# A change to a kernel

A Trainium2 kernel in raw Bass. Each change is traced through the code before it is run; then its result is given, and at the end why.

## The inputs

The reference program's inputs, by name, type and shape:

~~~text
L0_attn_x: float32 [1, 2048, 128]
L0_attn_W1: float32 [128, 512]
L0_attn_b1: float32 [512]
L0_attn_W2: float32 [128, 128]
L0_attn_b2: float32 [128]
L0_attn_gamma: float32 [128]
L0_attn_beta: float32 [128]
L0_ffn_w_gate: float32 [352, 128]
L0_ffn_w_up: float32 [352, 128]
L0_ffn_w_down: float32 [128, 352]
~~~

## The kernel

This version passes the check below.

~~~python
from contextlib import ExitStack
import concourse.bass as bass
from concourse import mybir
F32 = mybir.dt.float32
BF16 = mybir.dt.bfloat16
U32 = mybir.dt.uint32
ALU = mybir.AluOpType
ACT = mybir.ActivationFunctionType
AX_X = mybir.AxisListType.X
P = 128
EPS = 1e-5
BLOCK = 16
FP4_MAX = 6.0
SCALE_MIN = 1e-12
JUST_BELOW = 1.0 - 2.0 ** -22
EXPONENT = 0x7F800000
Q_TERMS = (0, 0, 1, 1, 0, 2)
K_TERMS = (0, 1, 0, 1, 2, 0)
WIDTHS = (512, 512, 512, 256, 256)
class Count:
    def __init__(self):
        self.n = 0
    def next(self):
        self.n += 1
        return self.n
def build(nc, x, W1, b1, W2, b2, gamma, beta, w_gate, w_up, w_down, out):
    _, S, D = x.shape
    FF = w_gate.shape[0]
    HD = 8
    CH = 512
    NCH = S // CH
    KT = S // P
    TPC = CH // P
    SLOTS = 8
    M = 4
    FEAT = 3
    PARTS = 5
    TERMS = len(Q_TERMS)
    RING = 3
    SB = 3
    LAG = 2
    WARM_UP = 8
    KEEP_WARM = {"y": 5, "xqT": 33, "gate": 2, "hqT": 28, "down": 2}
    FT = [(0, P), (P, P), (2 * P, FF - 2 * P)]
    NBF = FF // BLOCK
    NBD = D // BLOCK
    assert D == P and len(FT) == 3 and sum(WIDTHS) == S
    x_v = x[0].rearrange("(t p) d -> p t d", p=P)
    out_v = out[0].rearrange("(t p) d -> p t d", p=P)
    Q0 = [sum(WIDTHS[:c]) for c in range(len(WIDTHS))]
    STEPS = [(c, g, i) for c, w in enumerate(WIDTHS) for g in range(M * w // CH) for i in range(KT)]
    BEGIN = [STEPS.index((c, 0, 0)) for c in range(len(WIDTHS))] + [len(STEPS)]
    M_ORDER = (0, 2, 1, 3)
    def ms(c, g):
        per = CH // WIDTHS[c]
        return M_ORDER[g * per:(g + 1) * per]
    AV = [6 + c % 2 for c in range(len(WIDTHS))]
    def spare_bank(at):
        return 13 - AV[STEPS[at - LAG][0]] if at >= LAG else 7
    PREP_AT = {0: ("k", 3), 1: ("v", 1), 3: ("v", 2), 5: ("v", 3), 8: ("u", 0), 10: ("q", 1), 12: ("u", 1),
               14: ("q", 2), 16: ("u", 2), 18: ("q", 3), 20: ("u", 3), 25: ("w2", 0), 29: ("gate", 0),
               33: ("up", 0), 38: ("down", 0)}
    PAIR_BASE = [67, 97, 131, 161, 195, 213, 231]
    PAIR_JOBS = {0: ("y", 0), 5: ("xqT", 0), 6: ("gate", 0), 7: ("gate", 1), 8: ("up", 0), 9: ("up", 1),
                 14: ("hqT", 0), 15: ("hqT", 1), 16: ("down", 0)}
    JOB_AT = {at: (kind, i, None) for at, (kind, i) in PREP_AT.items()}
    for p, base in enumerate(PAIR_BASE):
        JOB_AT |= {base + d: (kind, i, p) for d, (kind, i) in PAIR_JOBS.items()}
    JOBS = [JOB_AT[at] for at in sorted(JOB_AT)]
    JOB_BANK = [spare_bank(at) for at in sorted(JOB_AT)]
    job_no = {job: k for k, job in enumerate(JOBS)}
    ACT_JOBS = [k for k, (kind, i, p) in enumerate(JOBS)
                if kind in ("k", "q", "v", "u") or (kind == "gate" and p is not None)]
    VEC_JOBS = [k for k in range(len(JOBS)) if k not in ACT_JOBS]
    LAST = len(PAIR_BASE)
    assert 2 * (LAST + 1) == KT
    def pair_chunk(p):
        return max(c for c in range(len(WIDTHS)) if Q0[c] <= 2 * p * P)
    with ExitStack() as ctx:
        def sb(name, shape, dt=F32):
            return ctx.enter_context(nc.sbuf_tensor(name, shape, dt))
        def sem(name):
            return ctx.enter_context(nc.semaphore(name))
        ps = ctx.enter_context(nc.psum_tensor("ps", [P, 8, CH], F32))
        ident = sb("ident", [P, P])
        mean_mat = sb("mean_mat", [P, P])
        ones_row = sb("ones_row", [1, P])
        minus_half = sb("minus_half", [P, 1])
        eps_col = sb("eps_col", [P, 1])
        zeros = sb("zeros", [P, CH], BF16)
        table_probe = sb("table_probe", [P, 1])
        x_sb = sb("x_sb", [P, KT, D])
        w1_sb = sb("w1_sb", [D, 4 * D])
        w1_qk = sb("w1_qk", [D, 2, D])
        b1_col = sb("b1_col", [P, 3])
        BV = 3 * 32
        b1v_rows = sb("b1v_rows", [BV, D])
        b1v_resid = sb("b1v_resid", [BV, D])
        b1v_parts = sb("b1v_parts", [BV, 3, D], BF16)
        ones_bf16 = sb("ones_bf16", [BV, P], BF16)
        w2_sb = sb("w2_sb", [D, D])
        b2_row = sb("b2_row", [1, D])
        gamma_col = sb("gamma_col", [P, 1])
        beta_col = sb("beta_col", [P, 1])
        beta_mat = sb("beta_mat", [P, P])
        w2_gamma = sb("w2_gamma", [D, D])
        w2_centred = sb("w2_centred", [D, D])
        y_bias = sb("y_bias", [P, D])
        wgate_n = sb("wgate_n", [P, 3, D])
        wup_n = sb("wup_n", [P, 3, D])
        wdown_n = sb("wdown_n", [P, FF])
        wgate_t = sb("wgate_t", [D, FF])
        wup_t = sb("wup_t", [D, FF])
        wdown_t = sb("wdown_t", [P, 3, D])
        xT = sb("xT", [D, S])
        feat = sb("feat", [P, FEAT, CH])
        parts = sb("parts", [P, PARTS, 3, CH], BF16)
        uT = sb("uT", [P, S])
        v_sb = sb("v_sb", [P, 2, TPC * D])
        v_pad = sb("v_pad", [P, KT, M, D])
        k_stack = sb("k_stack", [P, SLOTS, S], BF16)
        q_stack = sb("q_stack", [P, SLOTS, S], BF16)
        attn = sb("attn", [P, RING, 2, 2, CH])
        zu = sb("zu", [P, CH])
        class Rows:
            def __init__(self, buffers):
                (self.stats, self.mv, self.ve, self.rstd, self.amax, self.scale, self.rscale, self.x1p,
                 self.x1, self.xn, self.magic, self.gate, self.hqT, self.x2) = buffers
        shapes = {"stats": [P, 6], "mv": [P, 3, 2], "ve": [P, 1], "rstd": [P, 3], "amax": [P, NBF],
                  "scale": [P, NBF], "rscale": [P, NBF], "x1p": [P, D], "x1": [P, D],
                  "xn": [P, FF], "magic": [P, FF], "gate": [P, FF], "hqT": [P, 3, P], "x2": [P, D]}
        ROWS = [Rows([sb(f"{name}_{k}", shape) for name, shape in shapes.items()]) for k in "ab"]
        xqT = sb("xqT", [D, 2, P])
        TAIL_SMALL, TAIL_GATE, TAIL_UP = (6, 7), (0, 4), (1, 5)
        x_loaded = [sem(f"x_loaded{c}") for c in range(NCH)]
        zeros_ready, ident_ready, consts_ready = sem("zeros_ready"), sem("ident_ready"), sem("consts_ready")
        b1k_loaded, b1_loaded = sem("b1k_loaded"), sem("b1_loaded")
        b1v_loaded, b1v_ready = sem("b1v_loaded"), sem("b1v_ready")
        w1_loaded, w_loaded, w1_qk_ready = sem("w1_loaded"), sem("w_loaded"), sem("w1_qk_ready")
        head_mm, head_act = sem("head_mm"), sem("head_act")
        split_done = sem("split_done")
        stack_zeroed, stack_zeroed_early = sem("stack_zeroed"), sem("stack_zeroed_early")
        v_zeroed, v_zeroed_early, v_padded = sem("v_zeroed"), sem("v_zeroed_early"), sem("v_padded")
        stacked = [[sem(f"stacked{n}_{go}") for go in range(3 if n < 5 else 1)] for n in range(2 * NCH)]
        scores_ready, attn_ready = sem("scores_ready"), sem("attn_ready")
        av_done, av_taken = sem("av_done"), sem("av_taken")
        job_made, job_by_act, job_by_vec = sem("job_made"), sem("job_by_act"), sem("job_by_vec")
        w2_ready, wq_ready = sem("w2_ready"), sem("wq_ready")
        vec_order, pool_order = sem("vec_order"), sem("pool_order")
        var_ready, rstd_ready = sem("var_ready"), sem("rstd_ready")
        xq_ready, hq_ready = sem("xq_ready"), sem("hq_ready")
        tail_y, tail_xqT, tail_xqT_copied = sem("tail_y"), sem("tail_xqT"), sem("tail_xqT_copied")
        tail_gate, tail_silu, tail_up = sem("tail_gate"), sem("tail_silu"), sem("tail_up")
        tail_hqT, tail_hqT_copied, tail_down = sem("tail_hqT"), sem("tail_hqT_copied"), sem("tail_down")
        x2_ready, out_written = sem("x2_ready"), [sem(f"out_written{k}") for k in "ab"]
        HEAD = [("xT", 0, 0), ("xT", 1, 1), ("k", 0, 2), ("q", 0, 3), ("xT", 2, 4), ("k", 1, 5), ("xT", 3, 7),
                ("v", 0, 6), ("k", 2, 7)]
        head_last = {job[2]: n for n, job in enumerate(HEAD)}
        head_no = {job[:2]: n for n, job in enumerate(HEAD)}
        SPLITS = [("k", 0), ("q", 0), ("k", 1), ("k", 2), ("k", 3), ("q", 1), ("q", 2), ("q", 3)]
        split_no = {job: n for n, job in enumerate(SPLITS)}
        W_LOADS = 9
        block = ctx.enter_context(nc.Block())
        GOES = (slice(0, None, 4), slice(2, None, 4), slice(1, None, 2))
        GO_OF = (0, 2, 1, 2)
        def stack(eng, n, go):
            kind, c = SPLITS[n]
            to, terms = (k_stack, K_TERMS) if kind == "k" else (q_stack, Q_TERMS)
            for part in range(3):
                eng.wait_ge(split_done, 3 * n + part + 1)
                for t in (t for t in range(TERMS) if terms[t] == part):
                    eng.dma_start(to[t::8, GOES[go], c * CH:(c + 1) * CH],
                                  parts[GOES[go], n % PARTS, part, :]).then_inc(stacked[n][go], 16)
        def stack_all(eng, n):
            kind, c = SPLITS[n]
            to, terms = (k_stack, K_TERMS) if kind == "k" else (q_stack, Q_TERMS)
            for part in range(3):
                eng.wait_ge(split_done, 3 * n + part + 1)
                for t in (t for t in range(TERMS) if terms[t] == part):
                    eng.dma_start(to[t::8, :, c * CH:(c + 1) * CH],
                                  parts[:, n % PARTS, part, :]).then_inc(stacked[n][0], 16)
        def wait_stack(eng, n, go=0):
            eng.wait_ge(stacked[n][go], 16 * TERMS)
        @block.sync
        def _(sp):
            sp.dma_start(x_sb[:, 0:TPC, :], x_v[:, 0:TPC, :]).then_inc(x_loaded[0], 16)
            sp.dma_start(w1_sb[:, :], W1).then_inc(w1_loaded, 16)
            for c in range(1, NCH):
                tiles = slice(c * TPC, (c + 1) * TPC)
                sp.dma_start(x_sb[:, tiles, :], x_v[:, tiles, :]).then_inc(x_loaded[c], 16)
            sp.wait_ge(zeros_ready, 2)
            for part in range(3):
                sp.dma_start(b1v_rows[32 * part:32 * part + 1, :],
                             b1[D:2 * D].rearrange("(a n) -> a n", a=1)).then_inc(b1v_loaded, 16)
            sp.wait_ge(stack_zeroed_early, 1)
            stack(sp, split_no[("k", 0)], 0)
            sp.wait_ge(stack_zeroed, 1)
            for c in range(1, NCH):
                stack(sp, split_no[("k", c)], 0)
            sp.wait_ge(stack_zeroed, 2)
            for go in (1, 2):
                for c in range(NCH):
                    stack(sp, split_no[("k", c)], go)
            sp.wait_ge(stack_zeroed, 3)
            for c in range(1, NCH):
                stack_all(sp, split_no[("q", c)])
            for n in range(KT):
                sp.wait_ge(x2_ready, n + 1)
                sp.dma_start(out_v[:, n, :], ROWS[n % 2].x2[:, :]).then_inc(out_written[n % 2], 16)
            for k in range(2):
                sp.wait_ge(out_written[k], 16 * (KT // 2))
        @block.gpsimd
        def _(pool):
            order = Count()
            def link(ins):
                ins.then_inc(pool_order, 1)
                pool.wait_ge(pool_order, order.next())
            link(pool.memset(ident[:, :], 0.0))
            pool.affine_select(out=ident[:, :], in_=ident[:, :], compare_op=ALU.not_equal, fill=1.0,
                               base=0, pattern=[[-1, P]], channel_multiplier=1).then_inc(ident_ready, 1)
            with nc.allow_non_contiguous_dma(reason="biases onto partitions"):
                for i in (2, 1):
                    col = b1[(i + 1) * D:(i + 2) * D].rearrange("(h s d a) -> h d s a", h=2, d=HD, a=1)
                    for half in range(2):
                        pool.dma_start(b1_col[half * 64:half * 64 + 64, i:i + 1], col[half]).then_inc(
                            b1k_loaded if i == 2 else b1_loaded, 16)
                pool.dma_start(b1_col[:, 0:1], b1[0:D].rearrange("(p a) -> p a", a=1)).then_inc(b1_loaded, 16)
            k_slots = k_stack[:, :, :].rearrange("p (a m) n -> p a m n", m=M)
            q_slots = q_stack[:, :, :].rearrange("p (a m) n -> p a m n", m=M)
            def zero(to):
                return pool.memset(to, 0.0)
            for a in range(2):
                done = zero(k_slots[:, a, 0, CH:S])
            done.then_inc(stack_zeroed, 1)
            pool.memset(ones_row[:, :], 1.0)
            pool.memset(mean_mat[:, :], 1.0 / D)
            pool.memset(minus_half[:, :], -0.5)
            pool.memset(eps_col[:, :], EPS)
            pool.memset(beta_mat[:, :], 1.0).then_inc(consts_ready, 1)
            pool.wait_ge(stack_zeroed_early, 2)
            stack(pool, split_no[("q", 0)], 0)
            def pad_v(c):
                if c == 0:
                    pool.wait_ge(v_zeroed_early, 1)
                    pool.wait_ge(head_act, head_no[("v", 0)] + 1)
                else:
                    pool.wait_ge(v_zeroed, c)
                    pool.wait_ge(job_by_act, ACT_JOBS.index(job_no[("v", c, None)]) + 1)
                for m in range(M):
                    src = v_sb[:, c % 2, :].rearrange("p (t j n) -> p t j n", t=TPC, j=4)
                    to = v_pad[:, c * TPC:(c + 1) * TPC, m, :].rearrange("p t (j n) -> p t j n", j=4)
                    cols = slice(m * HD, (m + 1) * HD)
                    last = pool.tensor_copy(to[:, :, :, cols], src[:, :, :, cols])
                last.then_inc(v_padded, 1)
            pad_v(0)
            zero(v_pad[:, TPC:2 * TPC, :, :]).then_inc(v_zeroed, 1)
            pad_v(1)
            zero(v_pad[:, 2 * TPC:3 * TPC, :, :]).then_inc(v_zeroed, 1)
            pad_v(2)
            zero(v_pad[:, 3 * TPC:4 * TPC, :, :]).then_inc(v_zeroed, 1)
            pad_v(3)
            for a in range(2):
                for m in range(1, M):
                    zero(q_slots[:, a, m, 0:CH])
                    done = zero(k_slots[:, a, m, :])
            done.then_inc(stack_zeroed, 1)
            pool.wait_ge(stack_zeroed, 2)
            for go in (1, 2):
                stack(pool, split_no[("q", 0)], go)
            for s in range(SLOTS):
                done = zero(q_stack[:, s, CH:S])
            done.then_inc(stack_zeroed, 1)
            loads = [(w2_sb[:, :], W2), (gamma_col[:, :], gamma.rearrange("(p a) -> p a", a=1)),
                     (beta_col[:, :], beta.rearrange("(p a) -> p a", a=1)),
                     (b2_row[:, :], b2.rearrange("(a n) -> a n", a=1))]
            for to, w in ((wgate_n, w_gate), (wup_n, w_up)):
                loads += [(to[:, 0:2, :], w[0:2 * P, :].rearrange("(t p) d -> p t d", p=P)),
                          (to[0:FT[2][1], 2, :], w[2 * P:FF, :])]
            loads.append((wdown_n[:, :], w_down))
            assert len(loads) == W_LOADS
            with nc.allow_non_contiguous_dma(reason="gamma and beta onto partitions"):
                for to, frm in loads:
                    pool.dma_start(to, frm).then_inc(w_loaded, 16)
            var_no = Count()
            for p in range(LAST + 1):
                for which in range(3):
                    for r in ROWS:
                        pool.wait_ge(var_ready, var_no.next())
                        link(pool.tensor_tensor(r.ve[:, :], r.mv[:, which, 1:2], eps_col[:, :], ALU.add))
                        pool.tensor_tensor(r.rstd[:, which:which + 1], r.ve[:, :], minus_half[:, :],
                                           ALU.pow).then_inc(rstd_ready, 1)
        @block.tensor
        def _(pe):
            def mm(to, lhsT, rhs, start=True, stop=True):
                return pe.matmul(to, lhsT, rhs, start=start, stop=stop, skip_group_check=True)
            def project(bank, kind, c):
                w = {"u": w1_sb[:, 0:D], "q": w1_qk[:, 0, :], "k": w1_qk[:, 1, :]}[kind]
                return mm(ps[:, bank, :], w, xT[:, c * CH:(c + 1) * CH])
            def project_v(bank, c):
                for i in range(TPC):
                    to = ps[:, bank, i * P:(i + 1) * P]
                    t = (c * TPC + i) * P
                    mm(to, xT[:, t:t + P], w1_sb[:, D:2 * D], start=(i == 0), stop=False)
                return mm(ps[:, bank, :], ones_bf16[:, :],
                          b1v_parts[:, 0:1, :].broadcast_to([BV, TPC, D]), start=False)
            pe.wait_ge(zeros_ready, 1)
            for _ in range(WARM_UP):
                mm(ps[:, 7, :], zeros[:, 0:P], zeros[:, :])
            pe.wait_ge(ident_ready, 1)
            before = {}
            for n, (kind, c, bank) in enumerate(HEAD):
                if bank in before:
                    pe.wait_ge(head_act, before[bank] + 1)
                before[bank] = n
                if kind == "xT":
                    pe.wait_ge(x_loaded[c], 16)
                    for i in range(TPC):
                        last = pe.transpose(ps[:, bank, i * P:(i + 1) * P], x_sb[:, c * TPC + i, :], ident[:, :])
                else:
                    pe.wait_ge(head_act, head_no[("xT", c)] + 1)
                    if (kind, c) == ("k", 0):
                        pe.wait_ge(w1_qk_ready, 1)
                    if kind == "v":
                        pe.wait_ge(b1v_ready, 1)
                        last = project_v(bank, c)
                    else:
                        last = project(bank, kind, c)
                last.then_inc(head_mm, 1)
            def wait_stacked(c, g, i):
                n_k, n_q = split_no[("k", i // TPC)], split_no[("q", Q0[c] // CH)]
                if c == 0:
                    for go in sorted({GO_OF[m] for m in ms(c, g)} - {GO_OF[m] for e in range(g) for m in ms(c, e)}):
                        if i % TPC == 0:
                            wait_stack(pe, n_k, go)
                        if i == 0:
                            wait_stack(pe, n_q, go)
                elif g == i == 0 and Q0[c] % CH == 0:
                    wait_stack(pe, n_q)
            def scores(at):
                c, g, i = STEPS[at]
                w = WIDTHS[c]
                wait_stacked(c, g, i)
                for a in range(2):
                    n = 2 * at + a
                    bank = 2 * (n % SB)
                    if n >= SB:
                        pe.wait_ge(attn_ready, n - SB + 1)
                    else:
                        pe.wait_ge(head_act, max(head_last[bank], head_last[bank + 1]) + 1)
                    for k, m in enumerate(ms(c, g)):
                        for half in range(2):
                            rows = slice(64 * half, 64 * half + 64)
                            last = mm(ps[:, bank + half, k * w:(k + 1) * w],
                                      k_stack[rows, M * a + m, i * P:(i + 1) * P],
                                      q_stack[rows, M * a + m, Q0[c]:Q0[c] + w])
                    last.then_inc(scores_ready, 1)
            def times_v(at):
                c, g, i = STEPS[at]
                w = WIDTHS[c]
                pe.wait_ge(attn_ready, 2 * (at + 1))
                if c == g == 0 and i % TPC == 0:
                    pe.wait_ge(v_padded, i // TPC + 1)
                if g == i == 0:
                    wait_spare(AV[c], at + LAG)
                for k, m in enumerate(ms(c, g)):
                    for a in range(2):
                        for half in range(2):
                            cols = slice(32 * (2 * half + a), 32 * (2 * half + a) + 32)
                            last = mm(ps[cols, AV[c], 0:w], v_pad[:, i, m, cols],
                                      attn[:, at % RING, a, half, k * w:(k + 1) * w],
                                      start=(m == M_ORDER[0] and i == 0), stop=(m == M_ORDER[-1] and i == KT - 1))
                last.then_inc(av_done, 1)
            def wait_job(k):
                if k in ACT_JOBS:
                    pe.wait_ge(job_by_act, ACT_JOBS.index(k) + 1)
                else:
                    pe.wait_ge(job_by_vec, VEC_JOBS.index(k) + 1)
            def wait_spare(bank, at):
                ks = [k for k, (a, b) in enumerate(zip(sorted(JOB_AT), JOB_BANK)) if b == bank and a < at]
                if ks:
                    wait_job(ks[-1])
                else:
                    pe.wait_ge(head_act, head_last[bank] + 1)
            def job(at):
                kind, i, p = JOB_AT[at]
                k = job_no[(kind, i, p)]
                bank = JOB_BANK[k]
                if k:
                    wait_job(k - 1)
                else:
                    pe.wait_ge(head_act, head_last[bank] + 1)
                if at >= BEGIN[1] + LAG:
                    pe.wait_ge(av_taken, STEPS[at - LAG][0])
                if p is not None:
                    last = behind(kind, i, p, bank)
                elif kind in ("u", "q", "k"):
                    last = project(bank, kind, i)
                elif kind == "v":
                    last = project_v(bank, i)
                elif kind == "w2":
                    pe.wait_ge(consts_ready, 1)
                    pe.wait_ge(w2_ready, 1)
                    mm(ps[:, bank, 0:D], mean_mat[:, :], w2_gamma[:, :])
                    mm(ps[:, bank, D:2 * D], beta_mat[:, :], w2_sb[:, :], stop=False)
                    last = mm(ps[:, bank, D:2 * D], ones_row[:, :], b2_row[:, :], start=False)
                elif kind == "down":
                    pe.wait_ge(wq_ready, 3)
                    for t, (f0, fn) in enumerate(FT):
                        last = pe.transpose(ps[0:fn, bank, t * P:(t + 1) * P], wdown_n[:, f0:f0 + fn], ident[:, :])
                else:
                    pe.wait_ge(wq_ready, 1 if kind == "gate" else 2)
                    src = wgate_n if kind == "gate" else wup_n
                    for t, (f0, fn) in enumerate(FT):
                        last = pe.transpose(ps[:, bank, f0:f0 + fn], src[0:fn, t, :], ident[0:fn, 0:fn])
                last.then_inc(job_made, 1)
            def y_of(tile, small, off):
                c = pair_chunk(tile // 2)
                z = zu[:, tile * P - Q0[c]:(tile + 1) * P - Q0[c]]
                pe.transpose(ps[:, small, off:off + P], z, ident[:, :])
                return mm(ps[:, small, off + P:off + 2 * P], z, w2_centred[:, :])
            def hqT_of(r, bank):
                for t, (f0, fn) in enumerate(FT):
                    last = pe.transpose(ps[0:fn, bank, t * P:(t + 1) * P], r.xn[:, f0:f0 + fn], ident[:, :])
                return last
            def down_of(r, small, off):
                for t, (f0, fn) in enumerate(FT):
                    last = mm(ps[:, small, off:off + D], r.hqT[0:fn, t, :], wdown_t[0:fn, t, :],
                              start=(t == 0), stop=(t == 2))
                return last
            def behind(kind, i, p, bank):
                if kind == "y":
                    y_of(2 * p, bank, 0)
                    return y_of(2 * p + 1, bank, 2 * P)
                if kind == "xqT":
                    pe.wait_ge(xq_ready, 2 * p + 2)
                    pe.transpose(ps[:, bank, 0:P], ROWS[0].xn[:, 0:D], ident[:, :])
                    return pe.transpose(ps[:, bank, P:2 * P], ROWS[1].xn[:, 0:D], ident[:, :])
                if kind == "gate":
                    return mm(ps[:, bank, 0:FF], xqT[:, i, :], wgate_t[:, :])
                if kind == "up":
                    return mm(ps[:, bank, 0:FF], xqT[:, i, :], wup_t[:, :])
                if kind == "hqT":
                    pe.wait_ge(hq_ready, 2 * p + i + 1)
                    return hqT_of(ROWS[i], bank)
                down_of(ROWS[0], bank, 0)
                return down_of(ROWS[1], bank, P)
            for at in range(len(STEPS)):
                scores(at)
                if at >= LAG:
                    times_v(at - LAG)
                if at in JOB_AT:
                    job(at)
            for at in range(len(STEPS) - LAG, len(STEPS)):
                times_v(at)
            def keep_warm(piece):
                for _ in range(KEEP_WARM.get(piece, 0)):
                    mm(ps[:, 2, :], zeros[:, 0:P], zeros[:, :])
            keep_warm("y")
            pe.wait_ge(av_taken, len(WIDTHS))
            for i in range(2):
                y_of(2 * LAST + i, TAIL_SMALL[i], 0).then_inc(tail_y, 1)
            keep_warm("xqT")
            for i, r in enumerate(ROWS):
                pe.wait_ge(xq_ready, 2 * LAST + i + 1)
                pe.transpose(ps[:, TAIL_SMALL[i], 0:P], r.xn[:, 0:D], ident[:, :]).then_inc(tail_xqT, 1)
            keep_warm("gate")
            for i in range(2):
                pe.wait_ge(tail_xqT_copied, i + 1)
                mm(ps[:, TAIL_GATE[i], 0:FF], xqT[:, i, :], wgate_t[:, :]).then_inc(tail_gate, 1)
            for i in range(2):
                mm(ps[:, TAIL_UP[i], 0:FF], xqT[:, i, :], wup_t[:, :]).then_inc(tail_up, 1)
            keep_warm("hqT")
            for i, r in enumerate(ROWS):
                pe.wait_ge(hq_ready, 2 * LAST + i + 1)
                hqT_of(r, TAIL_GATE[i]).then_inc(tail_hqT, 1)
            keep_warm("down")
            for i, r in enumerate(ROWS):
                pe.wait_ge(tail_hqT_copied, i + 1)
                down_of(r, TAIL_SMALL[i], 0).then_inc(tail_down, 1)
        @block.scalar
        def _(act):
            def silu(to, frm, **kw):
                return act.activation(to, frm, ACT.Silu, **kw)
            act.wait_ge(zeros_ready, 1)
            silu(table_probe[:, :], zeros[:, 0:1])
            def project(kind, c, bank):
                if kind == "v":
                    if c >= 2:
                        act.wait_ge(v_padded, c - 1)
                    return silu(v_sb[:, c % 2, :], ps[:, bank, :])
                if kind == "u":
                    return silu(uT[:, c * CH:(c + 1) * CH], ps[:, bank, :], bias=b1_col[:, 0:1])
                n = split_no[(kind, c)]
                if n >= FEAT:
                    act.wait_ge(split_done, 3 * (n - FEAT + 1))
                return silu(feat[:, n % FEAT, :], ps[:, bank, :],
                            bias=b1_col[:, 1:2] if kind == "q" else b1_col[:, 2:3])
            for n, (kind, c, bank) in enumerate(HEAD):
                act.wait_ge(head_mm, n + 1)
                if kind == "xT":
                    last = act.activation(xT[:, c * CH:(c + 1) * CH], ps[:, bank, :], ACT.Copy)
                else:
                    if (kind, c) == ("k", 0):
                        act.wait_ge(b1k_loaded, 32)
                    elif (kind, c) == ("q", 0):
                        act.wait_ge(b1_loaded, 48)
                    last = project(kind, c, bank)
                last.then_inc(head_act, 1)
            def job(at):
                kind, i, p = JOB_AT[at]
                k = job_no[(kind, i, p)]
                if k not in ACT_JOBS:
                    return
                act.wait_ge(job_made, k + 1)
                if p is None:
                    project(kind, i, JOB_BANK[k]).then_inc(job_by_act, 1)
                else:
                    silu(ROWS[i].gate[:, :], ps[:, JOB_BANK[k], 0:FF]).then_inc(job_by_act, 1)
            for at in range(len(STEPS)):
                for a in range(2):
                    n = 2 * at + a
                    act.wait_ge(scores_ready, n + 1)
                    if a == 0 and at >= RING:
                        act.wait_ge(av_done, at - RING + 1)
                    b = 2 * (n % SB)
                    silu(attn[:, at % RING, a, :, :], ps[:, b:b + 2, :]).then_inc(attn_ready, 1)
                    if a == 0 and at - 1 in JOB_AT:
                        job(at - 1)
            for i in range(2):
                act.wait_ge(tail_xqT, i + 1)
                act.activation(xqT[:, i, :], ps[:, TAIL_SMALL[i], 0:P], ACT.Copy).then_inc(tail_xqT_copied, 1)
            for i, r in enumerate(ROWS):
                act.wait_ge(tail_gate, i + 1)
                silu(r.gate[:, :], ps[:, TAIL_GATE[i], 0:FF]).then_inc(tail_silu, 1)
            for i, r in enumerate(ROWS):
                act.wait_ge(tail_hqT, i + 1)
                fn = FT[2][1]
                act.activation(r.hqT[:, 0:2, :].rearrange("p t n -> p (t n)"), ps[:, TAIL_GATE[i], 0:2 * P], ACT.Copy)
                act.activation(r.hqT[0:fn, 2, :], ps[0:fn, TAIL_GATE[i], 2 * P:3 * P], ACT.Copy).then_inc(
                    tail_hqT_copied, 1)
        @block.vector
        def _(dve):
            order = Count()
            rstd_no = Count()
            def link(ins):
                ins.then_inc(vec_order, 1)
                dve.wait_ge(vec_order, order.next())
            def wait_made(kind, i, p):
                k = job_no[(kind, i, p)]
                dve.wait_ge(job_made, k + 1)
                return JOB_BANK[k]
            def wait_taken(kind, i, p):
                dve.wait_ge(job_by_vec, VEC_JOBS.index(job_no[(kind, i, p)]) + 1)
            def split(kind, c):
                n = split_no[(kind, c)]
                if (kind, c) in head_no:
                    dve.wait_ge(head_act, head_no[(kind, c)] + 1)
                else:
                    dve.wait_ge(job_by_act, ACT_JOBS.index(job_no[(kind, c, None)]) + 1)
                if n >= PARTS:
                    for go in range(3):
                        wait_stack(dve, n - PARTS, go)
                f, p = feat[:, n % FEAT, :], parts[:, n % PARTS, :, :]
                dve.tensor_copy(p[:, 0, :], f).then_inc(split_done, 1)
                dve.wait_ge(split_done, 3 * n + 1)
                link(dve.tensor_tensor(f, f, p[:, 0, :], ALU.subtract))
                dve.tensor_copy(p[:, 1, :], f).then_inc(split_done, 1)
                dve.wait_ge(split_done, 3 * n + 2)
                dve.tensor_tensor(p[:, 2, :], f, p[:, 1, :], ALU.subtract).then_inc(split_done, 1)
            class Blocks:
                def __init__(self, src, dst, nparts, nb, r):
                    def wide(t):
                        return t.unsqueeze(2).broadcast_to([nparts, nb, BLOCK])
                    self.src, self.dst = src, dst
                    self.amax, self.scale = r.amax[0:nparts, 0:nb], r.scale[0:nparts, 0:nb]
                    self.rscale = r.rscale[0:nparts, 0:nb]
                    self.wide_scale, self.wide_rscale = wide(self.scale), wide(self.rscale)
                    self.xn, self.magic = r.xn[0:nparts, 0:nb * BLOCK], r.magic[0:nparts, 0:nb * BLOCK]
                    self.xn_blocks = self.xn.rearrange("p (b k) -> p b k", k=BLOCK)
                    self.step_before = None
            def fp4(tensors, done=None):
                def each(op):
                    for t in tensors:
                        if t.step_before is not None:
                            dve.wait_ge(vec_order, t.step_before)
                        op(t).then_inc(vec_order, 1)
                        t.step_before = order.next()
                each(lambda t: dve.tensor_reduce(t.amax, t.src, AX_X, ALU.max, apply_absolute_value=True))
                each(lambda t: dve.tensor_scalar(t.scale, t.amax, 1.0 / FP4_MAX, SCALE_MIN, ALU.mult, ALU.max))
                each(lambda t: dve.reciprocal(t.rscale, t.scale))
                each(lambda t: dve.scalar_tensor_tensor(out=t.xn_blocks, in0=t.src, scalar=JUST_BELOW,
                                                        in1=t.wide_rscale, op0=ALU.mult, op1=ALU.mult))
                each(lambda t: dve.tensor_scalar(t.magic.bitcast(U32), t.xn.bitcast(U32), EXPONENT, None,
                                                 ALU.bitwise_and))
                each(lambda t: dve.tensor_scalar(t.magic, t.magic, 1.0, 1.5 * 2.0 ** 22, ALU.max, ALU.mult))
                each(lambda t: dve.tensor_tensor(t.xn, t.xn, t.magic, ALU.add))
                each(lambda t: dve.tensor_tensor(t.xn, t.xn, t.magic, ALU.subtract))
                for t in tensors:
                    dve.wait_ge(vec_order, t.step_before)
                    last = dve.tensor_tensor(t.dst, t.xn_blocks, t.wide_scale, ALU.mult)
                    if done is not None:
                        last.then_inc(done, 1)
                return last
            def take_av(c):
                w = WIDTHS[c]
                dve.wait_ge(av_done, BEGIN[c + 1])
                for p in range(LAST):
                    if pair_chunk(p) == c - 1:
                        dve.wait_ge(job_made, job_no[("y", 0, p)] + 1)
                dve.scalar_tensor_tensor(out=zu[:, 0:w], in0=ps[:, AV[c], 0:w], scalar=1.0 / S,
                                         in1=uT[:, Q0[c]:Q0[c] + w], op0=ALU.mult, op1=ALU.mult).then_inc(av_taken, 1)
            def statistics(src, which, r):
                dve.bn_stats(r.stats[:, :], src)
                dve.drain()
                dve.bn_aggr(r.mv[:, which, :], r.stats[:, :]).then_inc(var_ready, 1)
            def normalise(src, to, which, r):
                return dve.tensor_scalar(to, src, r.mv[:, which, 0:1], r.rstd[:, which:which + 1],
                                         ALU.subtract, ALU.mult)
            def y_plus_x(r, y, tile):
                dve.wait_ge(rstd_ready, rstd_no.next())
                return dve.scalar_tensor_tensor(out=r.x1p[:, :], in0=y, scalar=r.rstd[:, 0:1],
                                                in1=x_sb[:, tile, :], op0=ALU.mult, op1=ALU.add)
            def quantised_x():
                tensors = []
                for r in ROWS:
                    dve.wait_ge(rstd_ready, rstd_no.next())
                    link(normalise(r.x1p[:, :], r.x1[:, :], 1, r))
                    tensors.append(Blocks(r.x1[:, :].rearrange("p (b k) -> p b k", k=BLOCK),
                                          r.xn[:, 0:D].rearrange("p (b k) -> p b k", k=BLOCK), P, NBD, r))
                fp4(tensors, xq_ready)
            def quantised_h():
                fp4([Blocks(r.gate[:, :].rearrange("p (b k) -> p b k", k=BLOCK),
                            r.xn[:, :].rearrange("p (b k) -> p b k", k=BLOCK), P, NBF, r) for r in ROWS], hq_ready)
            def finish(p):
                for i, r in enumerate(ROWS):
                    dve.wait_ge(rstd_ready, rstd_no.next())
                    if p:
                        dve.wait_ge(out_written[i], 16 * p)
                    normalise(r.x1p[:, :], r.x2[:, :], 2, r).then_inc(x2_ready, 1)
            def to_quantised_x(p):
                bank = wait_made("y", 0, p)
                for i, r in enumerate(ROWS):
                    statistics(ps[:, bank, 2 * i * P:(2 * i + 1) * P], 0, r)
                link(y_plus_x(ROWS[0], ps[:, bank, P:2 * P], 2 * p))
                y_plus_x(ROWS[1], ps[:, bank, 3 * P:4 * P], 2 * p + 1).then_inc(job_by_vec, 1)
                statistics(ROWS[0].x1p[:, :], 1, ROWS[0])
                wait_taken("y", 0, p)
                statistics(ROWS[1].x1p[:, :], 1, ROWS[1])
                quantised_x()
            def copy_xqT(p):
                bank = wait_made("xqT", 0, p)
                dve.tensor_copy(xqT[:, :, :].rearrange("d i n -> d (i n)"), ps[:, bank, 0:2 * P]).then_inc(job_by_vec, 1)
            def to_quantised_h(p):
                for i, r in enumerate(ROWS):
                    bank = wait_made("up", i, p)
                    dve.wait_ge(job_by_act, ACT_JOBS.index(job_no[("gate", i, p)]) + 1)
                    dve.tensor_tensor(r.gate[:, :], r.gate[:, :], ps[:, bank, 0:FF], ALU.mult).then_inc(job_by_vec, 1)
                wait_taken("up", 1, p)
                quantised_h()
            def copy_hqT(p):
                fn = FT[2][1]
                for i, r in enumerate(ROWS):
                    bank = wait_made("hqT", i, p)
                    dve.tensor_copy(r.hqT[:, 0:2, :].rearrange("p t n -> p (t n)"), ps[:, bank, 0:2 * P])
                    dve.tensor_copy(r.hqT[0:fn, 2, :], ps[0:fn, bank, 2 * P:3 * P]).then_inc(job_by_vec, 1)
            def to_out(p):
                bank = wait_made("down", 0, p)
                link(dve.tensor_tensor(ROWS[0].x1p[:, :], ps[:, bank, 0:D], ROWS[0].x1[:, :], ALU.add))
                dve.tensor_tensor(ROWS[1].x1p[:, :], ps[:, bank, D:2 * D], ROWS[1].x1[:, :],
                                  ALU.add).then_inc(job_by_vec, 1)
                statistics(ROWS[0].x1p[:, :], 2, ROWS[0])
                wait_taken("down", 0, p)
                statistics(ROWS[1].x1p[:, :], 2, ROWS[1])
                finish(p)
            k_slots = k_stack[:, :, :].rearrange("p (a m) n -> p a m n", m=M)
            q_slots = q_stack[:, :, :].rearrange("p (a m) n -> p a m n", m=M)
            dve.memset(zeros[:, :], 0.0).then_inc(zeros_ready, 1)
            dve.memset(b1v_rows[:, :], 0.0).then_inc(zeros_ready, 1)
            dve.memset(ones_bf16[:, :], 1.0)
            dve.memset(k_slots[:, 0, 0, 0:CH], 0.0)
            dve.memset(k_slots[:, 1, 0, 0:CH], 0.0).then_inc(stack_zeroed_early, 1)
            dve.memset(q_slots[:, 0, 0, 0:CH], 0.0)
            dve.memset(q_slots[:, 1, 0, 0:CH], 0.0).then_inc(stack_zeroed_early, 1)
            dve.memset(v_pad[:, 0:TPC, :, :], 0.0).then_inc(v_zeroed_early, 1)
            dve.wait_ge(w1_loaded, 16)
            for i in (1, 0):
                src = w1_sb[:, (2 + i) * D:(3 + i) * D].rearrange("k (h s d) -> k h d s", h=2, d=HD)
                for half in range(2):
                    to = w1_qk[:, i, half * 64:half * 64 + 64].rearrange("k (d s) -> k d s", d=HD)
                    last = dve.tensor_copy(to, src[:, half, :, :])
            last.then_inc(w1_qk_ready, 1)
            dve.wait_ge(b1v_loaded, 3 * 16)
            link(dve.tensor_copy(b1v_parts[:, 0, :], b1v_rows[:, :]))
            link(dve.tensor_tensor(b1v_resid[:, :], b1v_rows[:, :], b1v_parts[:, 0, :], ALU.subtract))
            link(dve.tensor_copy(b1v_parts[:, 1, :], b1v_resid[:, :]))
            link(dve.tensor_tensor(b1v_parts[:, 2, :], b1v_resid[:, :], b1v_parts[:, 1, :], ALU.subtract))
            dve.tensor_copy(b1v_parts[32:33, 0, :], b1v_parts[32:33, 1, :])
            dve.tensor_copy(b1v_parts[64:65, 0, :], b1v_parts[64:65, 2, :]).then_inc(b1v_ready, 1)
            for job in SPLITS[0:5]:
                split(*job)
            dve.wait_ge(w_loaded, 16 * W_LOADS)
            dve.wait_ge(consts_ready, 1)
            dve.tensor_scalar(w2_gamma[:, :], w2_sb[:, :], gamma_col[:, 0:1], None, ALU.mult)
            dve.tensor_scalar(beta_mat[:, :], beta_mat[:, :], beta_col[:, 0:1], None, ALU.mult).then_inc(w2_ready, 1)
            def quantise_rows(w):
                blocks = w[:, 0:2, :].rearrange("p t (b k) -> p (t b) k", k=BLOCK)
                link(fp4([Blocks(blocks, blocks, P, 2 * NBD, ROWS[0])]))
                fn = FT[2][1]
                blocks = w[0:fn, 2, :].rearrange("p (b k) -> p b k", k=BLOCK)
                fp4([Blocks(blocks, blocks, fn, NBD, ROWS[0])], wq_ready)
            quantise_rows(wgate_n)
            split("q", 1)
            quantise_rows(wup_n)
            split("q", 2)
            split("q", 3)
            blocks = wdown_n[:, :].rearrange("p (b k) -> p b k", k=BLOCK)
            fp4([Blocks(blocks, blocks, P, NBF, ROWS[0])], wq_ready)
            bank = wait_made("w2", 0, None)
            dve.tensor_tensor(w2_centred[:, :], w2_gamma[:, :], ps[:, bank, 0:D], ALU.subtract)
            dve.tensor_copy(y_bias[:, :], ps[:, bank, D:2 * D]).then_inc(job_by_vec, 1)
            wait_taken("w2", 0, None)
            dve.tensor_tensor(x_sb[:, :, :], x_sb[:, :, :], y_bias[:, :].unsqueeze(1).broadcast_to([P, KT, D]),
                              ALU.add)
            bank = wait_made("gate", 0, None)
            dve.tensor_copy(wgate_t[:, :], ps[:, bank, 0:FF]).then_inc(job_by_vec, 1)
            bank = wait_made("up", 0, None)
            dve.tensor_copy(wup_t[:, :], ps[:, bank, 0:FF]).then_inc(job_by_vec, 1)
            bank = wait_made("down", 0, None)
            dve.tensor_copy(wdown_t[:, 0:2, :].rearrange("p t n -> p (t n)"), ps[:, bank, 0:2 * P])
            fn = FT[2][1]
            dve.tensor_copy(wdown_t[0:fn, 2, :], ps[0:fn, bank, 2 * P:3 * P]).then_inc(job_by_vec, 1)
            for at in range(BEGIN[1], len(STEPS)):
                if at - LAG in BEGIN:
                    take_av(BEGIN.index(at - LAG) - 1)
                for p, base in enumerate(PAIR_BASE):
                    if at == base:
                        to_quantised_x(p)
                    elif at == base + 5:
                        copy_xqT(p)
                    elif at == base + 9:
                        to_quantised_h(p)
                    elif at == base + 15:
                        copy_hqT(p)
                    elif at == base + 16:
                        to_out(p)
            take_av(len(WIDTHS) - 1)
            for i, r in enumerate(ROWS):
                dve.wait_ge(tail_y, i + 1)
                statistics(ps[:, TAIL_SMALL[i], 0:P], 0, r)
            for i, r in enumerate(ROWS):
                link(y_plus_x(r, ps[:, TAIL_SMALL[i], P:2 * P], 2 * LAST + i))
                statistics(r.x1p[:, :], 1, r)
            quantised_x()
            for i, r in enumerate(ROWS):
                dve.wait_ge(tail_silu, i + 1)
                dve.wait_ge(tail_up, i + 1)
                link(dve.tensor_tensor(r.gate[:, :], r.gate[:, :], ps[:, TAIL_UP[i], 0:FF], ALU.mult))
            quantised_h()
            for i, r in enumerate(ROWS):
                dve.wait_ge(tail_down, i + 1)
                link(dve.tensor_tensor(r.x1p[:, :], ps[:, TAIL_SMALL[i], 0:D], r.x1[:, :], ALU.add))
                statistics(r.x1p[:, :], 2, r)
            finish(LAST)
_INS = ["L0_attn_x", "L0_attn_W1", "L0_attn_b1", "L0_attn_W2", "L0_attn_b2", "L0_attn_gamma", "L0_attn_beta",
        "L0_ffn_w_gate", "L0_ffn_w_up", "L0_ffn_w_down"]
def kernel(**inputs):
    import numpy as np
    import concourse.bacc as bacc
    from concourse.bass_utils import run_bass_kernel_spmd
    nc = bacc.Bacc("TRN2", target_bir_lowering=False, num_devices=1)
    arrays, args = {}, []
    for name in _INS:
        a = np.ascontiguousarray(inputs[name])
        arrays[f"in_{name}"] = a
        args.append(nc.dram_tensor(f"in_{name}", a.shape, mybir.dt.from_np(a.dtype), kind="ExternalInput").ap())
    shape = inputs["L0_attn_x"].shape
    out = nc.dram_tensor("out", shape, F32, kind="ExternalOutput").ap()
    build(nc, *args, out)
    r = run_bass_kernel_spmd(nc, [arrays], core_ids=[0])
    return r.results[0]["out"]
~~~

## The check

Each version is built for the chip and then run in the instruction-level simulator with its race detector on. The run must end, and the outputs must be finite and agree with the reference within bounds. A version can fail by a data race, a semaphore race, a deadlock, NaN or inf, wrong values, a read of memory that it has not written, or a refusal by the build. The simulator fills memory that was never written with NaN and refuses most reads of bytes that still belong to an earlier tile.

## Change 1, to the kernel above

~~~diff
--- before.py
+++ after.py
@@ -16,7 +16,7 @@
 EXPONENT = 0x7F800000
 Q_TERMS = (0, 0, 1, 1, 0, 2)
 K_TERMS = (0, 1, 0, 1, 2, 0)
-WIDTHS = (512, 512, 512, 256, 256)
+WIDTHS = (256,) * 8
 class Count:
     def __init__(self):
         self.n = 0
@@ -58,9 +58,9 @@
     def spare_bank(at):
         return 13 - AV[STEPS[at - LAG][0]] if at >= LAG else 7
     PREP_AT = {0: ("k", 3), 1: ("v", 1), 3: ("v", 2), 5: ("v", 3), 8: ("u", 0), 10: ("q", 1), 12: ("u", 1),
-               14: ("q", 2), 16: ("u", 2), 18: ("q", 3), 20: ("u", 3), 25: ("w2", 0), 29: ("gate", 0),
-               33: ("up", 0), 38: ("down", 0)}
-    PAIR_BASE = [67, 97, 131, 161, 195, 213, 231]
+               14: ("q", 2), 16: ("u", 2), 18: ("q", 3), 20: ("u", 3), 23: ("w2", 0), 26: ("gate", 0),
+               28: ("up", 0), 31: ("down", 0)}
+    PAIR_BASE = [45, 68, 100, 132, 164, 196, 228]
     PAIR_JOBS = {0: ("y", 0), 5: ("xqT", 0), 6: ("gate", 0), 7: ("gate", 1), 8: ("up", 0), 9: ("up", 1),
                  14: ("hqT", 0), 15: ("hqT", 1), 16: ("down", 0)}
     JOB_AT = {at: (kind, i, None) for at, (kind, i) in PREP_AT.items()}
@@ -141,7 +141,7 @@
         split_done = sem("split_done")
         stack_zeroed, stack_zeroed_early = sem("stack_zeroed"), sem("stack_zeroed_early")
         v_zeroed, v_zeroed_early, v_padded = sem("v_zeroed"), sem("v_zeroed_early"), sem("v_padded")
-        stacked = [[sem(f"stacked{n}_{go}") for go in range(3 if n < 5 else 1)] for n in range(2 * NCH)]
+        stacked = [[sem(f"stacked{n}_{go}") for go in range(2 if n < 5 else 1)] for n in range(2 * NCH)]
         scores_ready, attn_ready = sem("scores_ready"), sem("attn_ready")
         av_done, av_taken = sem("av_done"), sem("av_taken")
         job_made, job_by_act, job_by_vec = sem("job_made"), sem("job_by_act"), sem("job_by_vec")
@@ -161,8 +161,8 @@
         split_no = {job: n for n, job in enumerate(SPLITS)}
         W_LOADS = 9
         block = ctx.enter_context(nc.Block())
-        GOES = (slice(0, None, 4), slice(2, None, 4), slice(1, None, 2))
-        GO_OF = (0, 2, 1, 2)
+        GOES = (slice(0, None, 2), slice(1, None, 2))
+        GO_OF = (0, 1, 0, 1)
         def stack(eng, n, go):
             kind, c = SPLITS[n]
             to, terms = (k_stack, K_TERMS) if kind == "k" else (q_stack, Q_TERMS)
@@ -198,7 +198,7 @@
             for c in range(1, NCH):
                 stack(sp, split_no[("k", c)], 0)
             sp.wait_ge(stack_zeroed, 2)
-            for go in (1, 2):
+            for go in (1,):
                 for c in range(NCH):
                     stack(sp, split_no[("k", c)], go)
             sp.wait_ge(stack_zeroed, 3)
@@ -230,7 +230,7 @@
             def zero(to):
                 return pool.memset(to, 0.0)
             for a in range(2):
-                done = zero(k_slots[:, a, 0, CH:S])
+                done = zero(k_slots[:, a, 0:M:2, CH:S])
             done.then_inc(stack_zeroed, 1)
             pool.memset(ones_row[:, :], 1.0)
             pool.memset(mean_mat[:, :], 1.0 / D)
@@ -260,12 +260,12 @@
             zero(v_pad[:, 3 * TPC:4 * TPC, :, :]).then_inc(v_zeroed, 1)
             pad_v(3)
             for a in range(2):
-                for m in range(1, M):
+                for m in (1, 3):
                     zero(q_slots[:, a, m, 0:CH])
                     done = zero(k_slots[:, a, m, :])
             done.then_inc(stack_zeroed, 1)
             pool.wait_ge(stack_zeroed, 2)
-            for go in (1, 2):
+            for go in (1,):
                 stack(pool, split_no[("q", 0)], go)
             for s in range(SLOTS):
                 done = zero(q_stack[:, s, CH:S])
@@ -558,7 +558,7 @@
                 else:
                     dve.wait_ge(job_by_act, ACT_JOBS.index(job_no[(kind, c, None)]) + 1)
                 if n >= PARTS:
-                    for go in range(3):
+                    for go in range(2):
                         wait_stack(dve, n - PARTS, go)
                 f, p = feat[:, n % FEAT, :], parts[:, n % PARTS, :, :]
                 dve.tensor_copy(p[:, 0, :], f).then_inc(split_done, 1)
@@ -677,10 +677,10 @@
             dve.memset(zeros[:, :], 0.0).then_inc(zeros_ready, 1)
             dve.memset(b1v_rows[:, :], 0.0).then_inc(zeros_ready, 1)
             dve.memset(ones_bf16[:, :], 1.0)
-            dve.memset(k_slots[:, 0, 0, 0:CH], 0.0)
-            dve.memset(k_slots[:, 1, 0, 0:CH], 0.0).then_inc(stack_zeroed_early, 1)
-            dve.memset(q_slots[:, 0, 0, 0:CH], 0.0)
-            dve.memset(q_slots[:, 1, 0, 0:CH], 0.0).then_inc(stack_zeroed_early, 1)
+            dve.memset(k_slots[:, 0, 0:M:2, 0:CH], 0.0)
+            dve.memset(k_slots[:, 1, 0:M:2, 0:CH], 0.0).then_inc(stack_zeroed_early, 1)
+            dve.memset(q_slots[:, 0, 0:M:2, 0:CH], 0.0)
+            dve.memset(q_slots[:, 1, 0:M:2, 0:CH], 0.0).then_inc(stack_zeroed_early, 1)
             dve.memset(v_pad[:, 0:TPC, :, :], 0.0).then_inc(v_zeroed_early, 1)
             dve.wait_ge(w1_loaded, 16)
             for i in (1, 0):
~~~

### Trace

1. The diff, in order.
   - `WIDTHS` becomes eight chunks of 256. This moves `STEPS`, `BEGIN`, `Q0`, `AV`, `ms`, the spare banks and the number of `take_av` calls.
   - `PREP_AT` moves w2, gate, up and down to steps 23, 26, 28 and 31. `PAIR_BASE` becomes 45, 68, 100, 132, 164, 196, 228.
   - `stacked` has two semaphores for n < 5. `GOES` is now even slots and odd slots, and `GO_OF` is (0, 1, 0, 1).
   - sync and gpsimd stack only go 1 in the second round.
   - gpsimd first zeroes k slots m = 0, 2 over CH:S, and later only m = 1, 3.
   - `split` waits for two goes.
   - vector zeroes m = 0, 2 of k and q over 0:CH early.

2. Step arithmetic. The widths sum to 2048 = S. Each chunk has M*256/512 = 2 groups of 16 steps, so 32 steps, and 8 * 32 = 256. The old count was 3 * 64 + 2 * 32 = 256. `BEGIN` = 0, 32, ..., 256. `ms(c, 0)` = (0, 2) and `ms(c, 1)` = (1, 3). The total is unchanged, so the last score n = 511 still uses bank 2*(511 % 3) = 2, and `keep_warm` on bank 2 still follows `times_v(255)`, which waits `attn_ready` 512.

3. Does the slot mapping survive the new goes? For go 0, `to[t::8, 0::2]` is 16 partitions by 4 slots, against 64 rows `parts[0::2]`. Source element 4j+s is row 8j+2s and lands in partition t+8j, slot 2s. That is the same row = 8j+slot rule as go 1 with odd rows. Slot 4a+m is even exactly for m = 0, 2, which agrees with `GO_OF`. The counts match: 6 terms give 96, the value in `wait_stack`.

4. Is every stacked slot zeroed before its DMA, and none zeroed after it?
   - k even, 0:CH: vector, `stack_zeroed_early` 1, waited by sync before k0 go 0.
   - q even, 0:CH: vector, value 2, waited by gpsimd before q0 go 0.
   - k even, CH:S: gpsimd, `stack_zeroed` 1, waited before k1 to k3 go 0.
   - k odd over all columns and q odd over 0:CH: the `m in (1, 3)` loop, `stack_zeroed` 2, waited by both issuers before go 1.
   - q CH:S: value 3, before `stack_all`.
   The late loop no longer touches m = 2, so it cannot erase go 0 data. Cover is exact.

5. Does TensorE wait for all it reads? For c = 0, g = 0 the set is {0}: it waits k chunk go 0 at i = 0, 4, 8, 12 and q0 go 0 at i = 0. For g = 1 it is {1} minus {0}, so go 1. Chunk 1 has Q0 = 256 and 256 % 512 != 0, so it waits nothing; it reads q columns 256:512, and both goes of q0 and all k were awaited by step 28. Chunks 2, 4 and 6 start at 512, 1024 and 1536 and wait q1, q2 and q3 on index 0, the index `stack_all` raises. Chunks 3, 5 and 7 read the upper halves of those. Closed.

6. Banks. AV = 6, 7, 6, 7, .... Steps 2 to 33 spare bank 7, 34 to 65 spare 6, 66 to 97 spare 7. Prep jobs all end at 31 in bank 7. `times_v(32)` runs at 34 and `wait_spare(7, 34)` waits for down, job 31. Chunk 2 takes bank 6 at 66 and waits for pair 0's down at 61. Was chunk 0's sum read out first? Pair 0's y at 45 waits `av_taken` >= `STEPS[43][0]` = 1, earlier on the same queue. Last change: chunk 7 takes bank 7 at 226, waits pair 5's down at 212, and the job at 196 had waited `av_taken` >= 6, which covers chunk 5. No PSUM sharing is left.

7. `zu` and pairs. `pair_chunk(p)` = p. `take_av(0)` runs at 34. At 66 `take_av(1)` waits for y of pair 0 before overwriting `zu`. Pair 1's y at 68 waits `av_taken` 2. The middle case, y at 132, waits `STEPS[130][0]` = 4 and reads chunk 3. The last, y at 228, waits 7 and reads chunk 6; `take_av(7)` after the loop waits for it. Windows 45-61, 68-84, 100-116, 132-148, 164-180, 196-212 and 228-244 contain none of 34, 66, 98, 130, 162, 194, 226, so the vector order agrees with TensorE's job order.

8. Can the earlier prep jobs deadlock? TensorE stops at 23 for `w2_ready`. Vector needs five splits (k3's job is step 0) and `w_loaded`; gpsimd reaches its loads after v3 (job at 5) and the q0 stacks, none needing a step past 23. At 26 the wait is for w2 taken, which vector does after splits q1, q2, q3. Their ScalarE jobs are at 10, 14, 18, and the stacks they wait on (k0, q0, k1, both goes) need only `stack_zeroed` 2 and finished splits. ScalarE's q3 waits `split_done` 15, the five early splits. Then up at 28 and down at 31 each wait on the previous copy. Stalls are possible, a cycle is not. The `range(2)` in `split` indexes n-5 = 0, 1, 2, all with two semaphores.

9. Is `uT` complete at `take_av(0)`? u3 is job 20; TensorE's w2 job waits for it before step 31's product, and `av_done` 32 follows. The writes are ordered. The vector's `x_sb` update and `w2_centred` write precede its loop, and job waits carry `w2_centred` to TensorE.

10. Tail. `take_av(7)` reads bank 7, while pair 6 used bank 6. TensorE waits `av_taken` 8, raised after `to_out(6)` in vector order, so both banks 6 and 7 are free. Tiles 14 and 15 use `zu` offsets 0 and 128, with Q0[7] = 1792.

11. Legality and accumulation. The new memsets have two free dimensions over bf16 SBUF, with partitions in dim 0. Two score matmuls of 256 share a bank, each with start set; the Trainium skill's page "PSUM — Partial Sum Buffer" says this clears bits and not data, and neither accumulates afterwards. The AV group starts once per quadrant, at m = 0, i = 0, and has disjoint column tiles. No buffer grows.

12. Forecast: no fault was found. The riskiest new access is the go 0 DMA into slots m = 2, now much earlier, closed by the vector and gpsimd memsets over `0:M:2` under `stack_zeroed_early` and `stack_zeroed` 1. The next is bank 7 at step 34, closed by `wait_spare`. A pass is expected.

Verdict before the run: it passes the check (chance of passing: 92 in 100).

### Result

The version passed the check. It also gave the right result on a Trainium2 chip.

## Why change 1 passed

A near version deadlocked:

~~~text
DeadlockException: Deadlock detected!
simulate(): machine quiescent with 21 timeline(s) still parked — deadlock:
  core 0 I-1321: parked on SemWait { wait: SyncWait { sync_type: semaphore, id: 138, ant_name: Some("av_taken"), wait_mode: sem_ge_imm, wait_value: Some(1), wait_reg: None }, receive_overhead_ns: 12 }
  core 0 I-165: parked on SemWait { wait: SyncWait { sync_type: semaphore, id: 159, ant_name: Some("x2_ready"), wait_mode: sem_ge_imm, wait_value: Some(1), wait_reg: None }, receive_overhead_ns: 0 }
[cut]
~~~

From that version to this one:

~~~diff
--- before.py
+++ after.py
@@ -59,6 +59,6 @@
         return 13 - AV[STEPS[at - LAG][0]] if at >= LAG else 7
     PREP_AT = {0: ("k", 3), 1: ("v", 1), 3: ("v", 2), 5: ("v", 3), 8: ("u", 0), 10: ("q", 1), 12: ("u", 1),
-               14: ("q", 2), 16: ("u", 2), 18: ("q", 3), 20: ("u", 3), 25: ("w2", 0), 28: ("gate", 0),
-               30: ("up", 0), 38: ("down", 0)}
+               14: ("q", 2), 16: ("u", 2), 18: ("q", 3), 20: ("u", 3), 23: ("w2", 0), 26: ("gate", 0),
+               28: ("up", 0), 31: ("down", 0)}
     PAIR_BASE = [45, 68, 100, 132, 164, 196, 228]
     PAIR_JOBS = {0: ("y", 0), 5: ("xqT", 0), 6: ("gate", 0), 7: ("gate", 1), 8: ("up", 0), 9: ("up", 1),
~~~

With `WIDTHS = (256,) * 8`, `BEGIN[1]` falls from 64 to 32. The guard in TensorE's `job`, `if at >= BEGIN[1] + LAG:`, therefore starts at step 34 instead of 66. From there a job first waits for `av_taken`.

The vector queue raises `av_taken` only in its main loop and once after it, always after `bank = wait_made("down", 0, None)` and the copies into `wdown_t`. Every preparation job that the vector queue needs before `take_av(0)` must therefore come before step 34. Here the last is `31: ("down", 0)`, so it skips the guard. The old kernel's down at 38 was below 66.

The near version kept `38: ("down", 0)`. There `STEPS[36][0]` is 1, so TensorE waits `av_taken` >= 1 before making down. Vector waits for down's `job_made` before it can reach `take_av(0)`: a cycle. The message shows `av_taken` with `wait_value: Some(1)`, which is this wait, since only TensorE waits on `av_taken` and 38 is its first job past the guard; `x2_ready` at 1 is the output DMA starved behind it. Its w2, gate and up at 25, 28 and 30 already lay below 34, so only the move of down bears on this. The rule comes from the code's two in-order queues, and the message agrees.

The trace in hindsight. The forecast was right, but the deciding margin was only half traced. Step 6 notes that prep jobs "all end at 31" and treats this as a bank question. Step 8 claims "a cycle is not" possible without testing the `av_taken` guard against vector's `wait_made("down", 0, None)`; its conclusion holds because 31 < 34. Step 12 ranks the go 0 DMA as riskiest, while the near run broke on job placement.

Two numbers are false. Step 9, "u3 is job 20": it is job number 10, at step 20. Step 6, "down, job 31": it is job number 14, at step 31. Neither changes a conclusion. The pass supports the slot zeroing and stacking of steps 3 to 5 and the bank handovers of step 6.

To carry over. When chunk widths change a threshold such as `BEGIN[1] + LAG`, check each scheduled job against it: a job past the threshold waits on `av_taken`, so the vector queue must not need that job before its first `take_av`.
